# A change to a kernel

A Trainium2 kernel in raw Bass. Each change is traced through the code before it is run; then its result is given, and at the end why.

## The inputs

From the reference program:

~~~python
kernel_name = 'mk_perceiver_d1_seqx_r4_bc1ea7'
~~~

The reference program's inputs, by name, type and shape:

~~~text
x: float32 [32, 64, 256]
ctx_768: float32 [32, 1601, 192]
L0_xattn_w_q: float32 [256, 1024]
L0_xattn_w_kv: float32 [192, 2048]
L0_xattn_w_out: float32 [1024, 256]
L0_xattn_b_out: float32 [256]
L0_attn_time_decay: float32 [256]
L0_attn_time_first: float32 [256]
L0_attn_time_mix_key: float32 [1, 1, 256]
L0_attn_time_mix_value: float32 [1, 1, 256]
L0_attn_time_mix_receptance: float32 [1, 1, 256]
L0_attn_Wk: float32 [256, 256]
L0_attn_Wv: float32 [256, 256]
L0_attn_Wr: float32 [256, 256]
L0_attn_Wo: float32 [256, 256]
L0_attn_bo: float32 [256]
L0_ffn_w1: float32 [256, 1024]
L0_ffn_b1: float32 [1024]
L0_ffn_w2: float32 [1024, 256]
L0_ffn_b2: float32 [256]
~~~

## The kernel

This version passes the check below. Parts that the changes do not touch are left out, as marked.

~~~python
import numpy as np
import concourse.bass as bass
from concourse import mybir
from contextlib import ExitStack
F32 = mybir.dt.float32
F32R = mybir.dt.float32r
ALU = mybir.AluOpType
ACT = mybir.ActivationFunctionType
AX = mybir.AxisListType
P = 128
NB, NQ, DM = 32, 64, 256
NKV, DC = 1601, 192
NH, DH = 16, 64
INNER = NH * DH
HQ = NH * NQ
TOK = NB * NQ
TT = TOK // P
DCB = DC - P
SCALE = DH ** -0.5
EPS = 1e-5
def bits(ap):
    return ap.bitcast(F32)
# ... lines 23 to 27 left out
def project_queries(nc, x, w_q, wkT, qk_dram):
    KB = DM // P
    NC, CT = 4, TOK // 4
    CB = CT // NQ
    HP = NH // 2
    NSTG = 4
    PPB = HP // NSTG
    with ExitStack() as ctx:
        sb = lambda name, shape, dt=F32: ctx.enter_context(nc.sbuf_tensor("p1_" + name, shape, dt))
        pb = lambda name, shape: ctx.enter_context(nc.psum_tensor("p1_" + name, shape, F32))
        sem = lambda name: ctx.enter_context(nc.semaphore("p1_" + name))
# ... lines 39 to 54 left out
        x_in, wq_in, wk_in = sem("x_in"), sem("wq_in"), sem("wk_in")
# ... lines 56 to 61 left out
        stored = [sem(f"stored{i}") for i in range(NSTG)]
# ... lines 63 to 66 left out
        def _(sp):
            sp.dma_start(xt[:, :, :], x.rearrange("(t b) q d -> (b q) t d", b=P // NQ)).then_inc(x_in, 16)
# ... lines 69 to 71 left out
            with sp.Fori(0, NC) as c:
                for i in range(NSTG):
# ... lines 74 to 76 left out
                    for buf, rows in zip(staged[i], (slice(0, P), slice(P, DC))):
                        dst = qk_dram[bass.ds(c * CB, CB), rows, cols].rearrange("b c n -> c b n")
                        sp.dma_start(dst, buf[:, :, :, :].rearrange("p b h q -> p b (h q)")).then_inc(stored[i], 16)
# ... lines 80 to 82 left out
        def _(pool):
            identity(nc, pool, ident, ident_done)
            pool.wait_ge(wq_hi_done, 1)
            nc.gpsimd.tensor_tensor(wq_lo[:, :, :], wq[:, :, :], bits(wq_hi[:, :, :]), ALU.subtract).then_inc(wq_lo_done, 1)
            pool.wait_ge(wk_hi_done, 1)
            nc.gpsimd.tensor_tensor(wks_lo[:, :, :], wks[:, :, :], bits(wks_hi[:, :, :]), ALU.subtract).then_inc(wk_lo_done, 1)
        def evacuate(eng, scalar, c, j, first):
            i, jj = divmod(j, PPB)
            buf_a, buf_b = staged[i]
            for r in range(2):
                eng.wait_ge(qk_ready, c * NH + (2 * j + r + 1))
                if not first and jj == 0 and r == 0:
                    eng.wait_ge(stored[i], c * 32)
# ... lines 96 to 98 left out
                if scalar:
                    nc.scalar.activation(dst, src, ACT.Copy).then_inc(evac_act, 1)
# ... lines 101 to 103 left out
        def _(act):
            act.wait_ge(wq_in, 16)
            nc.scalar.activation(wq_hi[:, :, :], wq[:, :, :], ACT.Copy).then_inc(wq_hi_done, 1)
            act.wait_ge(stat_done, TT + TT + 1)
            nc.scalar.activation(std[:, 1, :], std[:, 0, :], ACT.Sqrt).then_inc(std_done, 1)
            act.wait_ge(wk_in, 32)
            nc.scalar.activation(wks_hi[:, :, :], wks[:, :, :], ACT.Copy).then_inc(wk_hi_done, 1)
            def x_hi(n):
                c, k = divmod(n, KB)
                act.wait_ge(tp_ready, n + 1)
                nc.scalar.activation(xT_hi[:, k, c * CT:(c + 1) * CT], tp[n % 2][:, :], ACT.Copy).then_inc(tp_hi, 1)
            def chunk(c, first):
                for j in range(HP):
                    act.wait_ge(q_ready, c * HP + (j + 1))
                    if not first or j >= 2:
                        act.wait_ge(qk_ready, c * NH + 2 * (j - 1))
                    s = stack[:, j % 2]
                    nc.scalar.activation(s[0:DH, 0, :], qp[j % 2][0:DH, :], ACT.Copy, scale=SCALE)
                    nc.scalar.activation(s[DH:P, 1, :], qp[j % 2][DH:P, :], ACT.Copy, scale=SCALE).then_inc(stack_hi, 1)
                    if j >= 1:
                        evacuate(act, True, c, j - 1, first)
                    elif not first:
                        evacuate(act, True, c - 1, HP - 1, False)
                    if first and j + AHEAD < NT:
                        x_hi(j + AHEAD)
# ... lines 129 to 135 left out
        def _(dve):
            dve.wait_ge(x_in, 16)
# ... lines 138 to 142 left out
            dve.wait_ge(stat_done, 2 * TT)
            nc.vector.tensor_scalar(std[:, 0, :], mv[:, :, 1], EPS, None, ALU.add).then_inc(stat_done, 1)
            dve.wait_ge(std_done, 1)
            newton_rstd(nc, dve, std, std_done)
            for t in range(TT):
                nc.vector.tensor_scalar(xt[:, t, :], xt[:, t, :], mv[:, t, 0:1], std[:, 3, t:t + 1],
                                        ALU.subtract, ALU.mult).then_inc(xn_done, 1)
            def x_lo(n):
# ... lines 151 to 153 left out
                nc.vector.tensor_tensor(xT_lo[:, k, cols], tp[n % 2][:, :], bits(xT_hi[:, k, cols]), ALU.subtract).then_inc(tp_lo, 1)
            def chunk(c, first):
                for j in range(HP):
                    dve.wait_ge(stack_hi, c * HP + (j + 1))
                    s, q = stack[:, j % 2], qp[j % 2]
                    nc.vector.scalar_tensor_tensor(s[DH:P, 0, :], q[0:DH, :], SCALE, bits(s[0:DH, 0, :]), ALU.mult, ALU.subtract)
                    nc.vector.scalar_tensor_tensor(s[0:DH, 1, :], q[DH:P, :], SCALE, bits(s[DH:P, 1, :]), ALU.mult,
                                                   ALU.subtract).then_inc(stack_lo, 1)
                    if j >= 1:
                        evacuate(dve, False, c, j - 1, first)
                    elif not first:
                        evacuate(dve, False, c - 1, HP - 1, False)
                    if first and j + AHEAD < NT:
                        x_lo(j + AHEAD)
# ... lines 168 to 174 left out
        def _(pe):
# ... lines 176 to 186 left out
            def q_pair(c, j, first):
# ... lines 188 to 194 left out
                terms = [(wh, xh, k) for k in range(KB) for wh, xh in ((wq_hi, xT_hi), (wq_lo, xT_hi), (wq_hi, xT_lo))]
# ... lines 196 to 214 left out
            def chunk(c, first, last):
                for j in range(HP):
                    if first and j + AHEAD < NT:
                        transposes(j + AHEAD)
                    if j + 1 < HP:
                        q_pair(c, j + 1, first)
                    elif not last:
                        q_pair(c + 1, 0, False)
                    qk_pair(c, j, first)
# ... lines 224 to 226 left out
            chunk(0, True, False)
            with pe.Fori(1, NC - 1) as c:
                chunk(c, False, False)
            chunk(NC - 1, False, True)
def newton_rstd(nc, dve, std, std_done):
    nc.vector.reciprocal(std[:, 2, :], std[:, 1, :]).then_inc(std_done, 1)
    dve.wait_ge(std_done, 2)
    nc.vector.tensor_tensor(std[:, 2, :], std[:, 2, :], std[:, 0, :], ALU.mult).then_inc(std_done, 1)
    dve.wait_ge(std_done, 3)
    nc.vector.tensor_tensor(std[:, 1, :], std[:, 1, :], std[:, 2, :], ALU.add).then_inc(std_done, 1)
# ... lines 237 to 239 left out
    nc.vector.tensor_scalar(std[:, 3, :], std[:, 2, :], 2.0, None, ALU.mult).then_inc(std_done, 1)
    dve.wait_ge(std_done, 6)
def attend(nc, ctx_in, ctxT_in, qk_dram, o_dram):
    G, R = 4, 32
    KT = -(-NKV // P)
    GK = KT * R
    PW = G * GK
    LG = (NKV - (G - 1) * GK) // R
    SB = HQ // P
    STEPS = SB * NB
    SPB = 2
    SPP = SPB * SB
    PPB = SB // 2
    LAG = 4
    OB = DC // R
    CW = NKV + NKV % 2
    C = 400
    CHUNKS = [(0, C), (C, 2 * C), (2 * C, 3 * C), (3 * C, CW)]
    CHALF = [(0, 2 * C), (2 * C, CW)]
    MID = 2 * C
    PLACE = [512 - C, 512, 3 * 512 - C, 3 * 512]
    UPPER, LOWER = slice(0, DCB), slice(DCB, P)
    ROWS_B = [(UPPER, LOWER), (LOWER, UPPER)]
    THALF = [(0, 6), (6, KT)]
    MOVES = 16 * G * G
    with ExitStack() as ctx:
        sb = lambda name, shape, dt=F32: ctx.enter_context(nc.sbuf_tensor("p2_" + name, shape, dt))
        pb = lambda name, shape: ctx.enter_context(nc.psum_tensor("p2_" + name, shape, F32))
        sem = lambda name: ctx.enter_context(nc.semaphore("p2_" + name))
        raw = sb("raw", [P, KT, DC])
        stage = sb("stage", [P, 2, HQ])
        nat = [sb(f"nat{i}", [P, KT, 2 * DC], F32R) for i in range(2)]
        ct_hi = [sb(f"ct_hi{i}", [P, 2, CW], F32R) for i in range(2)]
        ct_lo = [sb(f"ct_lo{i}", [P, CW], F32R) for i in range(2)]
        q_hi = [sb(f"q_hi{i}", [P, 2, HQ], F32R) for i in range(2)]
        q_lo = [sb(f"q_lo{i}", [P, 2, HQ], F32R) for i in range(2)]
        prob = sb("prob", [P, PW])
# ... lines 277 to 288 stand in the diff
        ct_a_hi_done, ct_a_done = sem("ct_a_hi_done"), sem("ct_a_done")
# ... lines 290 to 303 stand in the diff
        first_q = turned[:, 1:3, :].rearrange("p s n -> p (s n)")[:, 0:2 * HQ].rearrange("p (k n) -> p k n", n=HQ)
        first_b = turned[:, 3, 0:CW]
        by_step = lambda t: t.rearrange("p (i s x) -> p s i x", s=SB, x=R)
        stepped = lambda t: t.rearrange("p (s i x) -> p s i x", i=G, x=R)
        by_tile = lambda slot, t0, t1: landed[:, slot, :, t0:t1, :].rearrange("p i t x -> p t i x")
        def passes(eng, body):
            body(0, True, False)
            with eng.Fori(1, NB // SPB - 1) as r:
                body(r, False, False)
            body(NB // SPB - 1, False, True)
        @block.sync
        def _(sp):
            def load_raw(n):
                src = ctx_in[bass.ds(n, 1), :, :].rearrange("a k c -> (a k) c")
                for g in reversed(range(G)):
                    tiles = KT if g < G - 1 else LG
                    rows = src[g * GK:g * GK + tiles * R, :].rearrange("(t x) c -> x t c", x=R)
                    sp.dma_start(raw[g * R:(g + 1) * R, 0:tiles, :], rows).then_inc(raw_in, 16)
                tail = (G - 1) * GK + LG * R
                sp.dma_start(raw[(G - 1) * R:(G - 1) * R + NKV - tail, LG, :], src[tail:NKV, :]).then_inc(raw_in, 16)
            def load_ct_a(n, h, dst):
                lo, hi = CHALF[h]
                hi = min(hi, NKV)
                src = ctxT_in[bass.ds(n, 1), :, lo:hi].rearrange("a c k -> (a c) k")
                sp.dma_start(dst[:, 0:hi - lo], src[0:P, :]).then_inc(ct_a_in[h], 16)
            def load_ct_b(n, h, dst):
                lo, hi = CHALF[h]
                hi = min(hi, NKV)
                src = ctxT_in[bass.ds(n, 1), :, lo:hi].rearrange("a c k -> (a c) k")
                sp.dma_start(dst[0:DCB, 0:hi - lo], src[P:DC, :]).then_inc(ct_b_in[h], 16)
                sp.dma_start(dst[DCB:P, 0:hi - lo], src[P:DC, :]).then_inc(ct_b_in[h], 16)
            def load_qk(n, h, dst):
# ... lines 336 to 338 left out
                else:
                    sp.dma_start(dst[0:DCB], src[P:DC, :]).then_inc(qk_in[1], 16)
                    sp.dma_start(dst[DCB:P], src[P:DC, :]).then_inc(qk_in[1], 16)
            def move(m, par, fresh):
                sp.wait_ge(turned_done, m * 2 + 2)
                if not fresh:
                    sp.wait_ge(pt_lo_done, m * 4 - 4)
                slots = slice(2 * par, 2 * par + 2)
                for i in range(G):
                    for g in range(G):
                        dst = landed[g * R:(g + 1) * R, slots, i, :, :].rearrange("p s t x -> p s (t x)")
                        sp.dma_start(dst, turned[i * R:(i + 1) * R, slots, g * GK:(g + 1) * GK]).then_inc(moved[par], 16)
            def store(b, half):
                sp.wait_ge(o_done, b * SB + (half + 1) * (SB // 2))
                w = SB // 2
                dst = o_dram[bass.ds(b, 1), :, :].rearrange("a (k x) (i n) -> i x (a k) n", x=R, i=G)
                for i in range(G):
                    src = o_t[i * R:(i + 1) * R, :, half * w:(half + 1) * w, :].rearrange("p k s x -> p k (s x)")
                    sp.dma_start(dst[i, :, :, half * w * R:(half + 1) * w * R], src).then_inc(stored[half], 16)
            def body(r, first, last):
                for u in range(SPB):
# ... lines 360 to 403 left out
            store(NB - 1, 0)
            store(NB - 1, 1)
            for s in stored:
                sp.wait_ge(s, 16 * G * NB)
        @block.gpsimd
        def _(pool):
# ... lines 410 to 414 left out
            nc.gpsimd.memset(raw[(G - 1) * R:P, :, :], 0.0).then_inc(padded, 1)
            pool.wait_ge(padded, 5)
            def low(p, slot):
                for h, (t0, t1) in enumerate(THALF):
                    pool.wait_ge(pt_hi_done, p * 2 + (h + 1))
                    nc.gpsimd.tensor_tensor(pt_lo[:, t0:t1, :, :], by_tile(slot, t0, t1), bits(pt_hi[:, t0:t1, :, :]),
                                            ALU.subtract).then_inc(pt_lo_done, 1)
            def prepare(n, u, par, ends):
                if u in (0, 1) and not ends:
                    lo, hi = CHALF[u]
                    pool.wait_ge(ct_a_hi_done, n * 2 + (3 + u))
                    nc.gpsimd.tensor_tensor(ct_lo[1 - par][:, lo:hi], stage[:, u, 0:hi - lo], bits(ct_hi[1 - par][:, 0, lo:hi]),
                                            ALU.subtract).then_inc(ct_a_done, 1)
                if u in (3, 4) and not ends:
                    pool.wait_ge(q_hi_done, n * 2 + u)
                    nc.gpsimd.tensor_tensor(stepped(q_lo[1 - par][:, u - 3, :]), by_step(stage[:, u - 3, :]),
                                            bits(stepped(q_hi[1 - par][:, u - 3, :])), ALU.subtract).then_inc(q_done, 1)
                if u in (6, 7) and not ends:
                    lo, hi = CHALF[u - 6]
                    pool.wait_ge(ct_b_hi_done, n * 2 + (u - 3))
                    pool.wait_ge(pt_lo_done, (n * SB + u - LAG) * 2 + 2)
                    for c in (2 * (u - 6), 2 * (u - 6) + 1):
                        (c0, c1), rows = CHUNKS[c], ROWS_B[c % 2][1]
                        dst = ct_hi[1 - par][rows, 1, c0:c1]
                        nc.gpsimd.tensor_tensor(dst, stage[rows, u - 6, c0 - lo:c1 - lo], bits(dst), ALU.subtract).then_inc(ct_b_done, 1)
                    pool.wait_ge(ct_b_done, n * 4 + (2 * u - 6))
            def prepare_nat(n, h, par):
# ... lines 442 to 444 left out
                nc.gpsimd.tensor_tensor(x[:, t0:t1, DC:2 * DC], raw[:, t0:t1, :], bits(x[:, t0:t1, 0:DC]),
                                        ALU.subtract).then_inc(nat_done, 1)
            def body(r, first, last):
                for j in range(SPP):
                    u, n, par = j % SB, r * SPB + j // SB, j // SB
                    begins, ends = first and j < SB, last and j >= SB
                    if not (first and j < LAG):
                        low(r * SPP + (j - LAG), j % 4)
                    prepare(n, u, par, ends)
                    if u == 2 and not begins:
                        prepare_nat(n, 1, par)
                    if u == 5 and not ends:
                        prepare_nat(n + 1, 0, 1 - par)
            passes(pool, body)
            for j in range(LAG):
# ... lines 460 to 471 stand in the diff
                    act.wait_ge(acc_ready, p)
                for t0, t1 in THALF:
                    nc.scalar.activation(pt_hi[:, t0:t1, :, :], by_tile(slot, t0, t1), ACT.Copy).then_inc(pt_hi_done, 1)
            def prepare(n, u, par, ends):
                if u in (0, 1) and not ends:
                    lo, hi = CHALF[u]
                    act.wait_ge(ct_a_in[u], n * 16 + 32)
                    nc.scalar.activation(ct_hi[1 - par][:, 0, lo:hi], stage[:, u, 0:hi - lo], ACT.Copy).then_inc(ct_a_hi_done, 1)
                if u in (3, 4) and not ends:
                    act.wait_ge(qk_in[u - 3], (n * 16 + 32) * (u - 2))
                    nc.scalar.activation(stepped(q_hi[1 - par][:, u - 3, :]), by_step(stage[:, u - 3, :]), ACT.Copy).then_inc(q_hi_done, 1)
                if u in (6, 7) and not ends:
                    lo, hi = CHALF[u - 6]
                    act.wait_ge(ct_b_in[u - 6], n * 32 + 64)
                    nc.scalar.activation(ct_hi[1 - par][:, 1, lo:hi], stage[:, u - 6, 0:hi - lo], ACT.Copy).then_inc(ct_b_hi_done, 1)
            def prepare_nat(n, h, par, fresh):
                t0, t1 = THALF[h]
                act.wait_ge(raw_in, n * 80 + 80)
                if not fresh:
                    act.wait_ge(acc_ready, n * SB - SB)
                nc.scalar.activation(nat[par][:, t0:t1, 0:DC], raw[:, t0:t1, :], ACT.Copy).then_inc(nat_hi_done, 1)
            def step(r, j, first):
                s, par = r * SPP + j, j % 2
                act.wait_ge(max_done, s + 1)
                if not (first and j == 0):
                    act.wait_ge(turned_done, s)
                for h, (lo, hi, at, done) in enumerate(((0, MID, PLACE[0], exp_left), (MID, NKV, PLACE[2], exp_done))):
                    nc.scalar.activation(prob[:, lo:hi], scores[:, at:at + hi - lo], ACT.Exp, bias=negmax[:, par:par + 1],
# ... lines 500 to 506 stand in the diff
                    high(p, (r * (SPP // 4) + j // 4) * MOVES, j % 4, first and j == LAG)
            def body(r, first, last):
                for j in range(SPP):
                    u, n, par = j % SB, r * SPB + j // SB, j // SB
                    begins, ends = first and j < SB, last and j >= SB
                    raise_high(r, j, first)
                    drain(r, j, first)
                    prepare(n, u, par, ends)
                    if u == 2 and not begins:
                        prepare_nat(n, 1, par, first and j < 2 * SB)
                    if u == 5 and not ends:
                        prepare_nat(n + 1, 0, 1 - par, begins)
                    step(r, j, first)
            for h in range(2):
                act.wait_ge(ct_a_in[h], 16)
            nc.scalar.activation(ct_hi[0][:, 0, :], first_a, ACT.Copy).then_inc(ct_a_hi_done, 2)
            for k in range(2):
                act.wait_ge(qk_in[k], 16 * (k + 1))
                nc.scalar.activation(stepped(q_hi[0][:, k, :]), by_step(first_q[:, k, :]), ACT.Copy).then_inc(q_hi_done, 1)
            for h in range(2):
                act.wait_ge(ct_b_in[h], 32)
            nc.scalar.activation(ct_hi[0][:, 1, :], first_b, ACT.Copy).then_inc(ct_b_hi_done, 2)
            act.wait_ge(raw_in, 80)
            nc.scalar.activation(nat[0][:, :, 0:DC], raw[:, :, :], ACT.Copy).then_inc(nat_hi_done, 2)
            act.wait_ge(padded, 5)
            passes(act, body)
            for j in range(LAG + 1):
                drain(NB // SPB, j, False)
                if j < LAG:
# ... lines 536 to 560 stand in the diff
                nc.vector.tensor_reduce(halfmax[:, par, 1:2], scores[:, PLACE[2]:PLACE[2] + NKV - MID], AX.X, ALU.max,
# ... lines 562 to 568 stand in the diff
                nc.vector.transpose(turned[:, j % 4, :], prob[:, :]).then_inc(turned_done, 1)
                nc.vector.tensor_reduce(rowtot[:, par:par + 1], rowsum[:, par, :], AX.X, ALU.add).then_inc(rowtot_done, 1)
                dve.wait_ge(rowtot_done, s + 1)
                nc.vector.reciprocal(rinv[:, j % SB:j % SB + 1], rowtot[:, par:par + 1]).then_inc(rinv_done, 1)
            def body(r, first, last):
                for j in range(SPP):
                    step(r, j, first)
            dve.wait_ge(ct_a_hi_done, 2)
            nc.vector.tensor_tensor(ct_lo[0][:, :], first_a, bits(ct_hi[0][:, 0, :]), ALU.subtract).then_inc(ct_a_done, 2)
            for k in range(2):
                dve.wait_ge(q_hi_done, k + 1)
                nc.vector.tensor_tensor(stepped(q_lo[0][:, k, :]), by_step(first_q[:, k, :]), bits(stepped(q_hi[0][:, k, :])),
                                        ALU.subtract).then_inc(q_done, 1)
            dve.wait_ge(ct_b_hi_done, 2)
            for c, (c0, c1) in enumerate(CHUNKS):
                dst = ct_hi[0][ROWS_B[c % 2][1], 1, c0:c1]
                nc.vector.tensor_tensor(dst, first_b[ROWS_B[c % 2][1], c0:c1], bits(dst), ALU.subtract).then_inc(ct_b_done, 1)
            dve.wait_ge(nat_hi_done, 2)
# ... lines 587 to 593 stand in the diff
                s, b, par = r * SPP + j, r * SPB + j // SB, j // SB
                if j % SB == 0:
# ... lines 596 to 616 stand in the diff
                if not (first and k < 2):
                    pe.wait_ge(acc_read, p - 1)
                for h, (t0, t1) in enumerate(THALF):
                    if k % SB == 0:
# ... lines 621 to 630 stand in the diff
                    step_scores(r, j, first)
                    if not (first and j < LAG):
                        product(r, j, first)
            passes(pe, body)
            for j in range(LAG):
                product(NB // SPB, j, False)
def attention_output(nc, w_kv, w_out, b_out, x, o_dram, resid):
    NC, CT = 4, TOK // 4
    CB, CTT = CT // NQ, CT // P
    HP = NH // 2
    DEEP = 4
    W = 2 * NQ
    with ExitStack() as ctx:
        sb = lambda name, shape, dt=F32: ctx.enter_context(nc.sbuf_tensor("p3_" + name, shape, dt))
        pb = lambda name, shape: ctx.enter_context(nc.psum_tensor("p3_" + name, shape, F32))
        sem = lambda name: ctx.enter_context(nc.semaphore("p3_" + name))
# ... lines 647 to 650 left out
        bias = sb("bias", [P, DM])
        oa = [sb(f"oa{i}", [P, CB, W]) for i in range(DEEP)]
        ob = [sb(f"ob{i}", [DCB, CB, W]) for i in range(DEEP)]
        oa_hi = [sb(f"oa_hi{i}", [P, CB, W], F32R) for i in range(DEEP)]
        oa_lo = [sb(f"oa_lo{i}", [P, CB, W], F32R) for i in range(DEEP)]
        ob_both = [sb(f"ob_both{i}", [P, CB, W], F32R) for i in range(DEEP)]
        at_hi, at_lo = sb("at_hi", [P, HP, CT], F32R), sb("at_lo", [P, HP, CT], F32R)
        vp = [pb(f"vp{i}", [P, CT]) for i in range(2)]
        yp = [pb(f"yp{i}", [P, 512]) for i in range(2)]
        w_in, wo_in, x_in, b_in = sem("w_in"), sem("wo_in"), sem("x_in"), sem("b_in")
        o_in = [sem(f"o_in{i}") for i in range(DEEP)]
        zeroed, lo_zeroed, w_hi_done, w_lo_done, biased = sem("zeroed"), sem("lo_zeroed"), sem("w_hi"), sem("w_lo"), sem("biased")
        oa_hi_done, ob_hi_done, oa_lo_done, ob_lo_done = sem("oa_hi"), sem("ob_hi"), sem("oa_lo"), sem("ob_lo")
# ... lines 664 to 666 left out
        def over_chunks(eng, chunk):
            chunk(0, True, False)
            with eng.Fori(1, NC - 1) as c:
                chunk(c, False, False)
            chunk(NC - 1, False, True)
        def split_next(c, j, last, split):
            if j + DEEP < HP:
                split(c, j + DEEP)
            elif not last:
                split(c + 1, j + DEEP - HP)
        @block.sync
        def _(sp):
            sp.dma_start(wv[:, 0, :], w_kv[0:P, INNER:2 * INNER]).then_inc(w_in, 16)
            for half in (slice(0, DCB), slice(DCB, P)):
                sp.dma_start(wv[half, 1, :], w_kv[P:DC, INNER:2 * INNER]).then_inc(w_in, 16)
            def load(c, j, fresh):
                if not fresh:
                    sp.wait_ge(oa_lo_done, c * HP + (j - DEEP + 1))
                    sp.wait_ge(ob_lo_done, c * HP + (j - DEEP + 1))
                src = o_dram[bass.ds(c * CB, CB), :, j * W:(j + 1) * W]
                for dst, rows in ((oa[j % DEEP], slice(0, P)), (ob[j % DEEP], slice(P, DC))):
                    sp.dma_start(dst[:, :, :], src[:, rows, :].rearrange("b c n -> c b n")).then_inc(o_in[j % DEEP], 16)
            for j in range(DEEP):
                load(0, j, True)
            sp.dma_start(wo[:, :, :], w_out.rearrange("(j p) n -> p j n", p=P)).then_inc(wo_in, 16)
            sp.dma_start(resid[:, :, :], x.rearrange("(t b) q d -> (b q) t d", b=P // NQ)).then_inc(x_in, 16)
            sp.dma_start(bias[:, :], b_out.rearrange("(a n) -> a n", a=1).partition_broadcast(P)).then_inc(b_in, 16)
            for j in range(DEEP, HP):
                load(0, j, False)
            with sp.Fori(1, NC) as c:
                for j in range(HP):
                    load(c, j, False)
# ... lines 699 to 721 stand in the diff
        @block.scalar
        def _(act):
            act.wait_ge(w_in, 48)
            act.wait_ge(zeroed, 1)
            for blk in range(2):
                for r in range(2):
                    dst, src = wv_place(wv_hi, blk, r)
                    nc.scalar.activation(dst, src, ACT.Copy).then_inc(w_hi_done, 1)
            def split(c, j, fresh=False):
                i = j % DEEP
                act.wait_ge(o_in[i], c * (HP // DEEP * 32) + (j // DEEP + 1) * 32)
                if not fresh:
                    act.wait_ge(v_ready, c * HP + (j - DEEP + 1))
                nc.scalar.activation(oa_hi[i][:, :, :], oa[i][:, :, :], ACT.Copy).then_inc(oa_hi_done, 1)
                nc.scalar.activation(ob_both[i][0:DCB], ob[i][:, :, :], ACT.Copy).then_inc(ob_hi_done, 1)
            def chunk(c, first, last):
                for j in range(HP):
                    act.wait_ge(v_ready, c * HP + (j + 1))
                    if j == 0 and not first:
                        act.wait_ge(y_ready, c * CTT)
                    nc.scalar.activation(at_hi[:, j, :], vp[j % 2][:, :], ACT.Copy).then_inc(at_hi_done, 1)
                    split_next(c, j, last, split)
            for j in range(DEEP):
                split(0, j, True)
            act.wait_ge(wo_in, 16)
            nc.scalar.activation(wo_hi[:, :, :], wo[:, :, :], ACT.Copy).then_inc(w_hi_done, 1)
            over_chunks(act, chunk)
        @block.vector
        def _(dve):
            nc.vector.memset(bits(wv_lo[:, :, :, :, :]), 0.0).then_inc(lo_zeroed, 1)
            dve.wait_ge(lo_zeroed, 1)
            for blk in range(2):
                for r in range(2):
                    dst, src = wv_place(wv_lo, blk, r)
                    hi, _ = wv_place(wv_hi, blk, r)
                    dve.wait_ge(w_hi_done, blk * 2 + r + 1)
# ... lines 758 to 763 stand in the diff
            def chunk(c, first, last):
                for j in range(HP):
                    dve.wait_ge(at_hi_done, c * HP + (j + 1))
                    nc.vector.tensor_tensor(at_lo[:, j, :], vp[j % 2][:, :], bits(at_hi[:, j, :]),
                                            ALU.subtract).then_inc(at_lo_done, 1)
                    split_next(c, j, last, split)
                for t in range(CTT):
                    if t == 0:
                        dve.wait_ge(biased, CTT if first else TT)
                    dve.wait_ge(y_ready, c * CTT + (t + 1))
                    tile = resid[:, bass.ds(c * CTT + t, 1), :].rearrange("p a d -> p (a d)")
                    nc.vector.tensor_tensor(tile, yp[t % 2][:, 0:DM], tile, ALU.add).then_inc(y_added, 1)
            for j in range(DEEP):
                split(0, j)
            dve.wait_ge(w_hi_done, 5)
            nc.vector.tensor_tensor(wo_lo[:, :, :], wo[:, :, :], bits(wo_hi[:, :, :]), ALU.subtract).then_inc(w_lo_done, 1)
            over_chunks(dve, chunk)
        @block.tensor
        def _(pe):
            def values(c, j, first):
                i = j % DEEP
                pe.wait_ge(oa_lo_done, c * HP + (j + 1))
# ... lines 786 to 788 left out
                terms = []
                for r in range(2):
                    h = slice(r * NQ, (r + 1) * NQ)
                    a_hi, a_lo, b_both = oa_hi[i][:, :, h], oa_lo[i][:, :, h], ob_both[i][:, :, h]
                    terms += [(wv_hi[:, 0, j, r, :], a_hi), (wv_lo[:, 0, j, r, :], a_hi), (wv_hi[:, 0, j, r, :], a_lo),
                              (wv_hi[:, 1, j, r, :], b_both), (wv_lo[:, 1, j, r, :], b_both)]
                for m, (w, o) in enumerate(terms):
                    last = nc.tensor.matmul(vp[j % 2][:, :].rearrange("p (b q) -> p b q", q=NQ), w, o,
                                            start=m == 0, stop=m == len(terms) - 1)
                last.then_inc(v_ready, 1)
            def output(c, t, first):
# ... lines 800 to 803 left out
                tok = slice(t * P, (t + 1) * P)
                for j in range(HP):
                    if t == 0 and j == HP - 1:
                        pe.wait_ge(at_lo_done, (c + 1) * HP)
                    for m, (a, w) in enumerate(((at_hi, wo_hi), (at_hi, wo_lo), (at_lo, wo_hi))):
# ... lines 809 to 811 left out
            def chunk(c, first, last):
                for j in range(HP):
                    values(c, j, first)
                if first:
                    pe.wait_ge(w_lo_done, 5)
                for t in range(CTT):
                    output(c, t, first)
            pe.wait_ge(w_lo_done, 4)
            over_chunks(pe, chunk)
def mix_and_feed(nc, channels, squares, bo, w1, b1_cols, w2, b2, resid, out):
    NC, CT = 4, TOK // 4
    CB, CTT = CT // NQ, CT // P
# ... lines 824 to 827 left out
    BR = 33
    with ExitStack() as ctx:
        sb = lambda name, shape, dt=F32: ctx.enter_context(nc.sbuf_tensor("p4_" + name, shape, dt))
        pb = lambda name, shape: ctx.enter_context(nc.psum_tensor("p4_" + name, shape, F32))
        sem = lambda name: ctx.enter_context(nc.semaphore("p4_" + name))
# ... lines 833 to 845 left out
        bias_raw, bias = sb("bias_raw", [BR, 2, DM]), sb("bias", [BR, 2, DM], F32R)
# ... lines 847 to 853 left out
        parts = [sb(f"parts{m}", [P, 3, CTT]) for m in range(2)]
# ... lines 855 to 868 left out
        sq_in, ch_in, b_in, w1_in, w2_in = sem("sq_in"), sem("ch_in"), sem("b_in"), sem("w1_in"), sem("w2_in")
# ... lines 870 to 881 left out
        y_ready, y_added, stored = sem("y_ready"), sem("y_added"), sem("stored")
# ... lines 883 to 887 left out
        def fresh(c):
# ... lines 889 to 898 left out
        def _(sp):
# ... lines 900 to 906 left out
            for n, v in enumerate((bo, b2)):
                for row in (0, BR - 1):
                    sp.dma_start(bias_raw[row:row + 1, n, :], v.rearrange("(a n) -> a n", a=1)).then_inc(b_in, 16)
            out_v = out.rearrange("(c u b) q d -> (b q) (c u) d", b=P // NQ, u=CTT)
            with sp.Fori(0, NC) as c:
                sp.wait_ge(y_added, (c + 1) * CTT)
                sp.dma_start(out_v[:, bass.ds(c * CTT, CTT), :], resid[:, bass.ds(c * CTT, CTT), :]).then_inc(stored, 16)
            sp.wait_ge(stored, NC * 16)
        @block.gpsimd
        def _(pool):
# ... lines 917 to 925 left out
            nc.gpsimd.memset(bits(ones[:, :]), 1.0).then_inc(ones_done, 1)
            def mixed_sub(c):
                for n in range(NM):
                    k, m = n // 3, n % 3
                    pool.wait_ge(mix_hi, c * NM + (n + 1))
                    nc.gpsimd.tensor_tensor(mixed_lo[:, m, k, :], mixed[:, m, :, :].rearrange("p b q -> p (b q)"),
                                            bits(mixed_hi[:, m, k, :]), ALU.subtract).then_inc(mix_lo, 1)
            def wkv_sub(c):
                for o in range(KB):
                    pool.wait_ge(wkv_hi_done, c * KB + (o + 1))
                    nc.gpsimd.tensor_tensor(wkv_lo[:, o, :], wkv[o][:, :], bits(wkv_hi[:, o, :]), ALU.subtract).then_inc(wkv_lo_done, 1)
            def feed_sub(c):
                for k in range(KB):
                    pool.wait_ge(tp_read[1], c * KB + (k + 1))
                    nc.gpsimd.tensor_tensor(zT_lo[:, k, :], zT[:, k, :], bits(zT_hi[:, k, :]), ALU.subtract).then_inc(zT_lo_done, 1)
            def hidden_sub(c):
                for f in range(FB):
# ... lines 943 to 945 left out
                    nc.gpsimd.tensor_tensor(hid_lo[:, f, :], hid[f % 2][:, :], bits(hid_hi[:, f, :]), ALU.subtract).then_inc(hid_lo_done, 1)
            def run(i, stages):
# ... lines 948 to 955 left out
                if isinstance(i, int) and i == -2:
                    pool.wait_ge(w2_hi_done, 1)
                    nc.gpsimd.tensor_tensor(w2_lo[:, :, :], w2_raw, bits(w2_hi[:, :, :]), ALU.subtract).then_inc(w2_lo_done, 1)
            passes(pool, run)
        @block.scalar
        def _(act):
            def first_weights():
# ... lines 963 to 965 left out
                nc.scalar.activation(td[:, 1, :], td[:, 0, :], ACT.Exp, scale=-1.0).then_inc(td_act, 1)
                act.wait_ge(sq_in, 64)
                nc.scalar.activation(sqT_hi[:, :, :, :], square, ACT.Copy).then_inc(sq_hi_done, 1)
# ... lines 969 to 1166 left out
        def _(pe):
# ... lines 1168 to 1180 left out
            def mixing(c, o):
# ... lines 1182 to 1189 left out
                for m in range(3):
                    terms = [t for k in range(KB) for t in split_terms(sqT_hi[:, m, k, cols], sqT_lo[:, m, k, cols],
# ... lines 1192 to 1195 left out
            def out_tile(t, which, blocks, a_hi, a_lo, w_hi, w_lo, ready):
                tok = slice(t * P, (t + 1) * P)
                terms = [(ones[:, :], bias[:, which, :])]
# ... lines 1199 to 1214 left out
            def feed_in(c, blocks):
                for f in blocks:
# ... lines 1217 to 1223 left out
                    terms = [t for k in range(KB) for t in split_terms(w1_hi[:, k, cols], w1_lo[:, k, cols],
# ... lines 1225 to 1270 left out
    columns = lambda vectors: np.stack([np.asarray(v).reshape(-1, P) for v in vectors]).transpose(2, 0, 1)
# ... lines 1272 to 1287 left out
def perceiver_layer(nc, t, qk_dram, o_dram, out):
    project_queries(nc, t["x"], t["w_q"], t["wkT"], qk_dram)
    attend(nc, t["ctx"], t["ctxT"], qk_dram, o_dram)
    with nc.sbuf_tensor("resid", [P, TT, DM], F32) as resid:
        attention_output(nc, t["w_kv"], t["w_out"], t["b_out"], t["x"], o_dram, resid)
        mix_and_feed(nc, t["channels"], t["squares"], t["bo"], t["w1"], t["b1"], t["w2"], t["b2"], resid, out)
~~~

## The check

Each version is built for the chip and then run in the instruction-level simulator with its race detector on. The run must end, and the outputs must be finite and agree with the reference within bounds. A version can fail by a data race, a semaphore race, a deadlock, NaN or inf, wrong values, a read of memory that it has not written, or a refusal by the build. The simulator fills memory that was never written with NaN and refuses most reads of bytes that still belong to an earlier tile.

## Change 1, to the kernel above

~~~diff
--- before.py
+++ after.py
@@ -277,12 +277,12 @@
         turned = sb("turned", [P, 4, PW])
         landed = sb("landed", [P, 4, G, KT, R])
         pt_hi, pt_lo = sb("pt_hi", [P, KT, G, R], F32R), sb("pt_lo", [P, KT, G, R], F32R)
-        part, o_q = sb("part", [P, DC]), sb("o_q", [P, DC])
+        o_sum, o_q = sb("o_sum", [P, DC]), sb("o_q", [P, DC])
         o_t = sb("o_t", [P, OB, SB, R])
         halfmax, negmax = sb("halfmax", [P, 2, 2]), sb("negmax", [P, 2])
         rowsum, rowtot, rinv = sb("rowsum", [P, 2, 2]), sb("rowtot", [P, 2]), sb("rinv", [P, SB])
         scores = pb("scores", [P, 2048])
-        acc = [pb(f"acc{i}", [P, 512]) for i in range(2)]
+        acc = [pb(f"acc{i}", [P, 2, 512]) for i in range(2)]
         raw_in = sem("raw_in")
         ct_a_in, ct_b_in, qk_in = ([sem(f"{x}_in{i}") for i in range(2)] for x in ("ct_a", "ct_b", "qk"))
         padded = sem("padded")
@@ -290,14 +290,14 @@
         ct_b_hi_done, ct_b_done = sem("ct_b_hi_done"), sem("ct_b_done")
         q_hi_done, q_done = sem("q_hi_done"), sem("q_done")
         nat_hi_done, nat_done = sem("nat_hi_done"), sem("nat_done")
-        left_ready, scores_ready = sem("left_ready"), sem("scores_ready")
+        own_done, left_ready, scores_ready = sem("own_done"), sem("left_ready"), sem("scores_ready")
         halfmax_done, max_done = sem("halfmax_done"), sem("max_done")
         exp_left, exp_done = sem("exp_left"), sem("exp_done")
         rowtot_done, rinv_done = sem("rowtot_done"), sem("rinv_done")
         turned_done = sem("turned_done")
         moved = [sem("moved0"), sem("moved1")]
         pt_hi_done, pt_lo_done = sem("pt_hi_done"), sem("pt_lo_done")
-        acc_ready, part_done, acc_read, o_done = sem("acc_ready"), sem("part_done"), sem("acc_read"), sem("o_done")
+        acc_ready, acc_read, o_scaled, o_done = sem("acc_ready"), sem("acc_read"), sem("o_scaled"), sem("o_done")
         stored = [sem("stored0"), sem("stored1")]
         block = ctx.enter_context(nc.Block())
         first_a = turned[:, 0, 0:CW]
@@ -460,12 +460,12 @@
                 low(STEPS + j - LAG, j % 4)
         @block.scalar
         def _(act):
-            def half_out(p, ring, par, fresh):
-                act.wait_ge(acc_ready, p + 1)
+            def scale_out(p, ring, fresh):
+                act.wait_ge(acc_read, p + 1)
                 act.wait_ge(rinv_done, p + 1)
                 if not fresh:
-                    act.wait_ge(acc_read, p)
-                nc.scalar.activation(part[:, :], acc[par][:, DC:2 * DC], ACT.Copy, scale=rinv[:, ring:ring + 1]).then_inc(part_done, 1)
+                    act.wait_ge(o_done, p)
+                nc.scalar.activation(o_q[:, :], o_sum[:, :], ACT.Copy, scale=rinv[:, ring:ring + 1]).then_inc(o_scaled, 1)
             def high(p, count, slot, fresh):
                 act.wait_ge(moved[slot // 2], count)
                 if not fresh:
@@ -500,7 +500,7 @@
                                          accum_out=rowsum[:, par, h:h + 1]).then_inc(done, 1)
             def drain(r, j, first):
                 if not (first and j < LAG + 1):
-                    half_out(r * SPP + (j - LAG - 1), (j - LAG - 1) % SB, (j - LAG - 1) % 2, first and j == LAG + 1)
+                    scale_out(r * SPP + (j - LAG - 1), (j - LAG - 1) % SB, first and j == LAG + 1)
             def raise_high(r, j, first):
                 if not (first and j < LAG):
                     p = r * SPP + (j - LAG)
@@ -536,25 +536,28 @@
                     raise_high(NB // SPB, j, False)
         @block.vector
         def _(dve):
-            def out(p, ring, par, fresh_half, first):
-                dve.wait_ge(part_done, p + 1)
-                if not first:
-                    dve.wait_ge(o_done, p)
-                nc.vector.scalar_tensor_tensor(o_q[:, :], acc[par][:, 0:DC], rinv[:, ring:ring + 1], part[:, :], ALU.mult,
-                                               ALU.add).then_inc(acc_read, 1)
-                dve.wait_ge(acc_read, p + 1)
-                if fresh_half is not None:
-                    dve.wait_ge(stored[ring // (SB // 2)], fresh_half)
-                nc.vector.transpose(o_t[:, :, ring, :], o_q[:, :].rearrange("p (k x) -> p k x", x=R)).then_inc(o_done, 1)
-            def drain(r, j, first):
+            def sum_out(r, j, first):
+                if first and j < LAG + 1:
+                    return
+                k = j - LAG - 1
+                p = r * SPP + k
+                dve.wait_ge(acc_ready, p + 1)
+                if not (first and k == 0):
+                    dve.wait_ge(o_scaled, p)
+                parts = acc[k % 2][:, :, 0:2 * DC].rearrange("p b (h c) -> p c b h", c=DC)
+                nc.vector.tensor_reduce(o_sum[:, :], parts, AX.XY, ALU.add).then_inc(acc_read, 1)
+            def turn_out(r, j, first):
                 if first and j < LAG + 1:
                     return
                 k = j - LAG - 1
                 ring, batch = k % SB, k // SB
-                fresh = ring % (SB // 2) != 0 or (first and batch == 0)
-                out(r * SPP + k, ring, k % 2, None if fresh else (r * SPB + batch) * (16 * G), first and k == 0)
+                dve.wait_ge(o_scaled, r * SPP + (k + 1))
+                if ring % (SB // 2) == 0 and not (first and batch == 0):
+                    dve.wait_ge(stored[ring // (SB // 2)], (r * SPB + batch) * (16 * G))
+                nc.vector.transpose(o_t[:, :, ring, :], o_q[:, :].rearrange("p (k x) -> p k x", x=R)).then_inc(o_done, 1)
             def step(r, j, first):
                 s, par = r * SPP + j, j % 2
+                sum_out(r, j, first)
                 dve.wait_ge(left_ready, s + 1)
                 nc.vector.tensor_reduce(halfmax[:, par, 0:1], scores[:, PLACE[0]:PLACE[0] + MID], AX.X, ALU.max, negate=True).then_inc(halfmax_done, 1)
                 dve.wait_ge(scores_ready, s + 1)
@@ -562,7 +565,7 @@
                                         negate=True).then_inc(halfmax_done, 1)
                 dve.wait_ge(halfmax_done, s * 2 + 2)
                 nc.vector.tensor_reduce(negmax[:, par:par + 1], halfmax[:, par, :], AX.X, ALU.min).then_inc(max_done, 1)
-                drain(r, j, first)
+                turn_out(r, j, first)
                 dve.wait_ge(exp_done, s + 1)
                 if not (first and j < 4):
                     dve.wait_ge(moved[j // 2 % 2], (r * (SPP // 4) + j // 4) * MOVES)
@@ -587,7 +590,8 @@
             nc.vector.tensor_tensor(nat[0][:, :, DC:2 * DC], raw[:, :, :], bits(nat[0][:, :, 0:DC]), ALU.subtract).then_inc(nat_done, 2)
             passes(dve, body)
             for j in range(LAG + 1):
-                drain(NB // SPB, j, False)
+                sum_out(NB // SPB, j, False)
+                turn_out(NB // SPB, j, False)
         @block.tensor
         def _(pe):
             def step_scores(r, j, first):
@@ -596,21 +600,25 @@
                     pe.wait_ge(ct_a_done, b * 2 + 2)
                     pe.wait_ge(q_done, b * 2 + 2)
                     pe.wait_ge(ct_b_done, b * 4 + 4)
-                q = lambda t, k: t[par][:, k, (j % SB) * P:(j % SB + 1) * P]
+                at = slice((j % SB) * P, (j % SB + 1) * P)
+                terms = ((q_hi[par][:, 0, at], ct_hi[par][:, 0, :]), (q_lo[par][:, 0, at], ct_hi[par][:, 0, :]),
+                         (q_hi[par][:, 0, at], ct_lo[par]), (q_hi[par][:, 1, at], ct_hi[par][:, 1, :]),
+                         (q_lo[par][:, 1, at], ct_hi[par][:, 1, :]))
+                def passes_of(chunk_pair, count, own):
+                    for m in range(count):
+                        w, x = terms[m]
+                        for rows, c in zip((UPPER, LOWER), chunk_pair):
+                            lo, hi = CHUNKS[c]
+                            last = nc.tensor.matmul(scores[:, PLACE[c]:PLACE[c] + hi - lo], w[rows], x[rows, lo:hi], start=own and m == 0,
+                                                    stop=not own and m == count - 1, skip_group_check=True)
+                    return last
                 for h in range(2):
                     if not (first and j == 0):
                         pe.wait_ge(exp_done if h else exp_left, s)
-                    for c in (2 * h, 2 * h + 1):
-                        lo, hi = CHUNKS[c]
-                        ct_a, ct_b, ct_al = (t[:, lo:hi] for t in (ct_hi[par][:, 0, :], ct_hi[par][:, 1, :], ct_lo[par]))
-                        terms = ((q(q_hi, 0), ct_a), (q(q_lo, 0), ct_a), (q(q_hi, 0), ct_al), (q(q_hi, 1), ct_b))
-                        for m, (w, x) in enumerate(terms):
-                            nc.tensor.matmul(scores[:, PLACE[c]:PLACE[c] + hi - lo], w, x, start=m == 0, stop=False)
-                    for c in (2 * h, 2 * h + 1):
-                        (lo, hi), rows = CHUNKS[c], ROWS_B[c % 2][0]
-                        last = nc.tensor.matmul(scores[:, PLACE[c]:PLACE[c] + hi - lo], q(q_lo, 1)[rows], ct_hi[par][rows, 1, lo:hi],
-                                                start=False, stop=True)
-                    last.then_inc(scores_ready if h else left_ready, 1)
+                    passes_of((2 * h, 2 * h + 1), len(terms), True).then_inc(own_done, 1)
+                for h in range(2):
+                    pe.wait_ge(own_done, s * 2 + (h + 1))
+                    passes_of((2 * h + 1, 2 * h), len(terms) - 1, False).then_inc(scores_ready if h else left_ready, 1)
             def product(r, j, first):
                 k = j - LAG
                 p, b, x = r * SPP + k, r * SPB + k // SB, nat[k // SB % 2]
@@ -621,10 +629,11 @@
                         pe.wait_ge(nat_done, b * 2 + (h + 1))
                     pe.wait_ge(pt_lo_done, p * 2 + (h + 1))
                     for t in range(t0, t1):
-                        nc.tensor.matmul(acc[k % 2][:, 0:2 * DC], pt_hi[:, t, :, :].rearrange("p i x -> p (i x)"), x[:, t, :], start=t == 0, stop=False,
-                                         skip_group_check=True)
-                        last = nc.tensor.matmul(acc[k % 2][:, 0:DC], pt_lo[:, t, :, :].rearrange("p i x -> p (i x)"), x[:, t, 0:DC], start=False,
-                                                stop=t == KT - 1, skip_group_check=True)
+                        for w, width in ((pt_hi, 2 * DC), (pt_lo, DC)):
+                            for i, rows in enumerate((UPPER, LOWER)):
+                                last = nc.tensor.matmul(acc[k % 2][:, i, 0:width], w[rows, t, :, :].rearrange("p i x -> p (i x)"),
+                                                        x[rows, t, 0:width], start=t == 0 and w is pt_hi, stop=t == KT - 1 and w is pt_lo,
+                                                        skip_group_check=True)
                 last.then_inc(acc_ready, 1)
             def body(r, first, last):
                 for j in range(SPP):
@@ -699,23 +708,10 @@
         @block.gpsimd
         def _(pool):
             nc.gpsimd.memset(bits(wv_hi[:, :, :, :, :]), 0.0).then_inc(zeroed, 1)
-            def split(c, j):
-                i = j % DEEP
-                pool.wait_ge(oa_hi_done, c * HP + (j + 1))
-                nc.gpsimd.tensor_tensor(oa_lo[i][:, :, :], oa[i][:, :, :], bits(oa_hi[i][:, :, :]),
-                                        ALU.subtract).then_inc(oa_lo_done, 1)
-            def chunk(c, first, last):
-                for j in range(HP):
-                    split_next(c, j, last, split)
-                    if first:
-                        if j == 0:
-                            pool.wait_ge(x_in, 16)
-                            pool.wait_ge(b_in, 16)
-                        for t in range(j * TT // HP, (j + 1) * TT // HP):
-                            nc.gpsimd.tensor_tensor(resid[:, t, :], resid[:, t, :], bias[:, :], ALU.add).then_inc(biased, 1)
-            for j in range(DEEP):
-                split(0, j)
-            over_chunks(pool, chunk)
+            pool.wait_ge(x_in, 16)
+            pool.wait_ge(b_in, 16)
+            for t in range(TT):
+                nc.gpsimd.tensor_tensor(resid[:, t, :], resid[:, t, :], bias[:, :], ALU.add).then_inc(biased, 1)
         def wv_place(dst, blk, r):
             half = slice(r * DH, (r + 1) * DH)
             return dst[:, blk, :, r, half], wv[:, blk, :].rearrange("p (j r d) -> p j r d", r=2, d=DH)[:, :, r, :]
@@ -758,6 +754,8 @@
                     nc.vector.tensor_tensor(dst, src, bits(hi), ALU.subtract).then_inc(w_lo_done, 1)
             def split(c, j):
                 i = j % DEEP
+                dve.wait_ge(oa_hi_done, c * HP + (j + 1))
+                nc.vector.tensor_tensor(oa_lo[i][:, :, :], oa[i][:, :, :], bits(oa_hi[i][:, :, :]), ALU.subtract).then_inc(oa_lo_done, 1)
                 dve.wait_ge(ob_hi_done, c * HP + (j + 1))
                 nc.vector.tensor_tensor(ob_both[i][DCB:P], ob[i][:, :, :], bits(ob_both[i][0:DCB]),
                                         ALU.subtract).then_inc(ob_lo_done, 1)
~~~

### Trace

1. Inventory, in diff order.
- SBUF: `part` becomes `o_sum`, both [P, 192]. PSUM: `acc[i]` goes from [P, 512] to [P, 2, 512].
- Semaphores: `part_done` goes; `own_done` and `o_scaled` come.
- ScalarE: `half_out` becomes `scale_out` (`o_sum` to `o_q`), called from `drain`.
- VectorE: `out` splits into `sum_out` (start of step and tail) and `turn_out` (old drain place and tail).
- TensorE `step_scores`: 64-row tiles in an own phase and a crossed phase. `product`: two row tiles into two banks.
- Phase 3: the `oa_lo` subtraction moves from GpSimd to VectorE; GpSimd keeps the memset and the `biased` adds.

2. PSUM space. `scores` is 2048 fp32 = 4 banks. Each `acc` is 1024 fp32 = 2 banks, twice = 4. The total is 8 banks, exactly 16 KiB per partition, and phase 2 opens no other PSUM tensor. It fits. SBUF is unchanged in size, and the semaphore count grows by one.

3. Score banks. PLACE = 112, 512, 1136, 1536. Chunk 0 covers 112..511 (bank 0), chunk 1 512..911 (bank 1), chunk 2 1136..1535 (bank 2), chunk 3 1536..1937 (bank 3). Each matmul stays in one bank.

4. Do different row tiles write one bank at the same time? The Trainium skill's PSUM page says that raises a collision. Own phase h=0: UPPER goes to chunk 0 and LOWER to chunk 1, for five terms; h=1 uses banks 2 and 3 likewise. The crossed phase h=0 is `(1, 0)`: UPPER to bank 1, LOWER to bank 0. Ahead of it stands `pe.wait_ge(own_done, s * 2 + (h + 1))`. At s=0 the waits are 1 and 2; at s=17 they are 35 and 36; at s=255 they are 511 and 512. Own passes add two per step, so the values match. The increment sits on the LOWER matmul only; does it cover the UPPER one before it? The TensorE page states that matmuls complete in program order, tiles included, so it does.

5. Next step against the crossed phase: own UPPER to bank 0 at s+1 follows crossed LOWER to bank 0 at s. `pe.wait_ge(exp_done if h else exp_left, s)`, at its next value, requires the exp of step s, which needed `max_done`, hence `left_ready` and `scores_ready`. Banks 2 and 3 are held by `exp_done`. Ordered.

6. Arithmetic of the scores. For even c, `ROWS_B[0]` leaves high parts in UPPER and low parts in LOWER of `ct_hi[..., 1, ...]`; odd c is the reverse. Terms 0 to 2 need both halves: own gives one, crossed the other. Term 3 gives q_hi·hi on own rows and q_hi·lo on crossed rows. Term 4, q_lo·hi, belongs to own rows only; the crossed count `len(terms) - 1` = 4 omits it. Own rows are UPPER for even and LOWER for odd chunks, matching `zip((UPPER, LOWER), chunk_pair)`. `start=own and m == 0` clears each bank once, before any crossed addition. The sum equals the old one. Widths 400 and 402 are the old ones, and 64-row fp32r operands on these slices were already used for the last term.

7. `product`. Per t: pt_hi UPPER to bank i=0 and LOWER to i=1, width 384; then pt_lo, width 192. A bank sees only one row tile. `start` is true for pt_hi at t=0 in both banks; later writes add where bits are set. The last matmul increments `acc_ready`, covering both banks by completion order.

8. `sum_out` view: `[:, :, 0:384]` as `p b (h c) -> p c b h` gives [P, 192, 2, 2], three free dimensions, strides 1, 512, 192. Reducing XY adds bank 0 and bank 1, hi and lo columns: the full product. There is one PSUM input, an fp32 result in SBUF, and reads of several banks in one instruction are allowed. Output [P, 192] matches the kept dimension.

9. Accumulator reuse. Product p waits `acc_read, p - 1`, meaning sums through p-2 are complete. p=2 waits 1, p=17 waits 16, p=255 waits 254. `acc[k % 2]` keeps parity, since SPP is 16. While VectorE reads one pair of banks, TensorE can only be in the other.

10. Small output buffers. `o_sum` is written at p after `o_scaled >= p`, so scale p-1 has read it; p=0 skips this. `o_q` is written at p after `acc_read >= p+1`, `rinv_done >= p+1` and `o_done >= p`, so transpose p-1 is complete. `turn_out` waits `o_scaled >= p+1`. `rinv` ring slot p%8 is rewritten at step p+8; `turn_out` for p at step p+5 has already waited on its reader.

11. `o_t` reuse. First body, j=13: k=8, ring 0, batch 1, wait `stored[0]` 64. Middle r=1, j=4: k=-1, ring 7, no wait. r=1, j=1: k=-4, ring 4, batch -1, wait `stored[1]` (2-1)·64 = 64. These are the former values. Tail r=16, j=0..4 gives p=251..255.

12. Could `sum_out` before the max reductions deadlock? At iteration j it waits product j-5, issued by TensorE in iteration j-1 after scores j-1, which need exp j-2. Product j-5 needs `pt_lo`, from ScalarE's raise in iteration j-1. It also waits scale j-6, from ScalarE iteration j-1. ScalarE at j then waits sum j-5, which VectorE issues before anything needing ScalarE at j. `turn_out` waits scale j-5, which ScalarE issues before its exp j. No cycle arises. In the tail, drain 251 precedes raise 252, and product 251 was issued in the last body iteration.

13. Own h=1 now waits `exp_done` before left scores are finished. That is exp s-1, which depends only on `scores_ready` of s-1. It closes. The `ct_hi`, `q_hi` and `nat` refill chains still hang on `scores_ready` or `acc_ready`, each on the last matmul of its reads.

14. Phase 3, removed GpSimd block. Its waits were `oa_hi_done`, `x_in`, `b_in`. VectorE now has `dve.wait_ge(oa_hi_done, c * HP + (j + 1))`. Overwriting `oa_lo[i]` needs TensorE done with j-4: ScalarE waits `v_ready, c * HP + (j - DEEP + 1)` before raising `oa_hi_done`. Loads wait `oa_lo_done`, still one per split.

15. Phase 3 progress. VectorE at j splits j+4 after at_lo j; ScalarE raises that split after v_ready j+1. For (c+1, 0), the load needs `oa_lo_done` (c+1)·8-3, done at VectorE j=0 of chunk c. TensorE's output waits at_lo of j=7, placed before that iteration's split. No cycle appears. The vp wait is left out.

16. `biased`: GpSimd keeps waits on `x_in` and `b_in` and adds tiles 0..15 in order. VectorE waits 4 for chunk 0, touching tiles 0..3 while GpSimd may be on tile 4 or later, then 16. Disjoint. `zeroed` still comes from the memset.

17. Weighing. No fault remains. The riskiest new access is the crossed row tile adding into a bank the other tile just wrote; `pe.wait_ge(own_done, s * 2 + (h + 1))` closes it. Residual doubt lies in how the build takes the XY reduction and the 64-row tiles. The forecast is that the version should pass.

Verdict before the run: it passes the check (chance of passing: 86 in 100).

### Result

The version passed the check. It also gave the right result on a Trainium2 chip.

## Why change 1 passed

A near version failed with a data race:

~~~text
PsumBankConflict: PSUM bank conflict (core 0): PE WRITE(p2_scores) and the earlier PE WRITE(p2_scores) both use PSUM bank 1, partitions 0-31, and nothing orders them: the earlier instruction is PE instruction #490 and engine PE is only synchronized with PE instructions through #480. PSUM collision: two Tensor Engine matmuls from different row tiles (stationary operands at SBUF partitions 64 and 0, tiling mode 64x128) write the same PSUM bank quadrant (partitions 0-127 and 0-127) without ordering. The PE array runs different row tiles of one tiling mode concurrently; on trn2 this is NRT error 1004 (PSUM_COLLISION) at 4 or more fp32 columns per matmul and silently wrong sums at 1-2 columns.
[cut]
~~~

From that version to this one:

~~~diff
--- before.py
+++ after.py
@@ -291,5 +291,5 @@
         q_hi_done, q_done = sem("q_hi_done"), sem("q_done")
         nat_hi_done, nat_done = sem("nat_hi_done"), sem("nat_done")
-        left_ready, scores_ready = sem("left_ready"), sem("scores_ready")
+        own_done, left_ready, scores_ready = sem("own_done"), sem("left_ready"), sem("scores_ready")
         halfmax_done, max_done = sem("halfmax_done"), sem("max_done")
         exp_left, exp_done = sem("exp_left"), sem("exp_done")
@@ -605,16 +605,19 @@
                          (q_hi[par][:, 0, at], ct_lo[par]), (q_hi[par][:, 1, at], ct_hi[par][:, 1, :]),
                          (q_lo[par][:, 1, at], ct_hi[par][:, 1, :]))
-                whole = len(terms) - 1
+                def passes_of(chunk_pair, count, own):
+                    for m in range(count):
+                        w, x = terms[m]
+                        for rows, c in zip((UPPER, LOWER), chunk_pair):
+                            lo, hi = CHUNKS[c]
+                            last = nc.tensor.matmul(scores[:, PLACE[c]:PLACE[c] + hi - lo], w[rows], x[rows, lo:hi], start=own and m == 0,
+                                                    stop=not own and m == count - 1, skip_group_check=True)
+                    return last
                 for h in range(2):
                     if not (first and j == 0):
                         pe.wait_ge(exp_done if h else exp_left, s)
-                    even, odd = 2 * h, 2 * h + 1
-                    for n in range(2 * whole + 1):
-                        for rows, mine, other in ((UPPER, even, odd), (LOWER, odd, even)):
-                            c, m = (mine, n) if n <= whole else (other, n - whole - 1)
-                            (lo, hi), (w, x) = CHUNKS[c], terms[m]
-                            last = nc.tensor.matmul(scores[:, PLACE[c]:PLACE[c] + hi - lo], w[rows], x[rows, lo:hi], start=n == 0,
-                                                    stop=n == 2 * whole, skip_group_check=True)
-                    last.then_inc(scores_ready if h else left_ready, 1)
+                    passes_of((2 * h, 2 * h + 1), len(terms), True).then_inc(own_done, 1)
+                for h in range(2):
+                    pe.wait_ge(own_done, s * 2 + (h + 1))
+                    passes_of((2 * h + 1, 2 * h), len(terms) - 1, False).then_inc(scores_ready if h else left_ready, 1)
             def product(r, j, first):
                 k = j - LAG
~~~

The easiest place to break is the hand-over of a score bank from one row tile to the other. In the own phase UPPER writes bank 0 and LOWER bank 1 (banks 2 and 3 for `h=1`); the crossed phase swaps them. `pe.wait_ge(own_done, s * 2 + (h + 1))` stands in front, and `.then_inc(own_done, 1)` sits on the last own matmul. That covers the earlier ones, because by the Trainium skill's TensorE page matmuls complete in program order. The next step's own writes are held by `exp_left` and `exp_done`.

The near version ran nine trips of `for n in range(2 * whole + 1)`. At n=5, `c` switches from `mine` to `other` with no wait, so UPPER enters bank 1, where LOWER had just written. The message names `p2_scores`, bank 1, stationary partitions 64 and 0, earlier instruction #490, with synchronization only through #480. The exact pair is likely LOWER's own term and UPPER's first crossed term. The deciding rule, in the message and on the PSUM page: different row tiles of one tiling mode must not write one bank quadrant unordered. `product` avoids the problem by giving each row tile its own bank `i`.

The trace in hindsight. The forecast was right. Step 4 decided it: waits of 1 and 2, 35 and 36, 511 and 512 recount correctly, and step 5 orders the following step. Two side remarks are false. Step 12 says "`pt_lo`, from ScalarE's raise"; GpSimd's `low` writes `pt_lo`, after ScalarE writes `pt_hi`. Step 13 says the exp of s-1 "depends only on `scores_ready` of s-1"; `step` waits on `max_done` and `turned_done` too. All of these belong to earlier work, so no cycle follows. Steps 13 and 15 rest partly on left-out lines, for refill loads and the `vp` wait. The pass settles that the build takes the XY reduction and the 64-row tiles, and the chip result was right as well.

To carry over. When matmuls are split into row tiles that swap PSUM banks mid-accumulation, check for a completion wait at each swap; TensorE program order alone does not keep two row tiles off one bank.
